# A change to a kernel

A Trainium2 kernel in Tile for eight cores. Each change is traced through the code before it is run; then its result is given, and at the end why.

## The inputs

From the reference program:

~~~python
kernel_name = 'mk_adj_ffn_d1_adj_r2_1264e5'
_drawn_inputs = setup_float32
def setup_float32(seed: int=0):
    np.random.seed(seed)
    _w = jnp.asarray
    def _rec_inputs():
        import jax
        import jax.numpy as jnp
        _gk = jax.random.key(0)
        x = -0.0002928 + 1 * jax.random.normal(jax.random.fold_in(_gk, 1), (4096, 256), jnp.float32)
        _w = (1.0 + jnp.arange(4096, dtype=jnp.float32)) ** (-0.5)
        _w = _w / _w.mean()
        _pij = jnp.clip(0.00390625 * _w[:, None] * _w[None, :], 0.0, 1.0)
        _a = jax.random.uniform(jax.random.fold_in(_gk, 2), (4096, 4096)) < _pij
        _a = jnp.logical_or(_a, jnp.swapaxes(_a, -1, -2))
        _a = jnp.logical_or(_a, jnp.eye(4096, dtype=bool))
        _af = _a.astype(jnp.float32)
        _af = _af * jax.random.uniform(jax.random.fold_in(_gk, 3), (4096, 4096), jnp.float32, 0.05, 5.41998)
        adj = _af
        return (x, adj)
    x, adj = _rec_inputs()
    def _L0_gnn_setup():
        import jax, jax.numpy as jnp
        import numpy as np
        N = 4096
        D = 256
        EPS = 1e-12
        key = jax.random.key(0)
        k1, k2 = jax.random.split(key)
        cur = jax.random.normal(k1, (N, D), dtype=jnp.float32)
        incidence_m = jax.random.normal(k2, (N, N), dtype=jnp.float32)
        return {'cur': cur, 'incidence_m': incidence_m}
    _L0_gnn_all = _L0_gnn_setup()
    _L0_gnn_in = {k: v for k, v in _L0_gnn_all.items() if k in ()}
    del _L0_gnn_all
    def _L0_ffn_setup():
        import jax, jax.numpy as jnp
        import numpy as np
        D = 256
        F = 1024
        E = 8
        K = 2
        B, S = (2, 2048)
        key = jax.random.key(0)
        ks = jax.random.split(key, 8)
        sd = 1.0 / np.sqrt(D)
        sf = 1.0 / np.sqrt(F)
        return {'x': jax.random.normal(ks[0], (B, S, D), dtype=jnp.float32), 'router_w': jax.random.uniform(ks[1], (D, E), jnp.float32, -sd, sd), 'router_b': jax.random.uniform(ks[2], (E,), jnp.float32, -sd, sd), 'w1': jax.random.uniform(ks[3], (E, D, F), jnp.float32, -sd, sd), 'b1': jax.random.uniform(ks[4], (E, F), jnp.float32, -sd, sd), 'w2': jax.random.uniform(ks[5], (E, F, D), jnp.float32, -sf, sf), 'b2': jax.random.uniform(ks[6], (E, D), jnp.float32, -sf, sf)}
    _L0_ffn_all = _L0_ffn_setup()
    _L0_ffn_in = {k: v for k, v in _L0_ffn_all.items() if k in ('router_w', 'router_b', 'w1', 'b1', 'w2', 'b2')}
    del _L0_ffn_all
    return {'x': x, 'adj': adj, 'L0_ffn_router_w': _L0_ffn_in['router_w'], 'L0_ffn_router_b': _L0_ffn_in['router_b'], 'L0_ffn_w1': _L0_ffn_in['w1'], 'L0_ffn_b1': _L0_ffn_in['b1'], 'L0_ffn_w2': _L0_ffn_in['w2'], 'L0_ffn_b2': _L0_ffn_in['b2']}
def setup_float32(seed=0):
    import zlib
    import numpy as np
    out = dict(_drawn_inputs(seed))
    spreads = {}
    factors = {'L0_ffn_b1': 5.751, 'L0_ffn_b2': 4.614}
    for name, (base, spread) in spreads.items():
        noise = np.random.default_rng([zlib.crc32(name.encode()), seed]).standard_normal(out[name].shape)
        drawn = base * np.exp(spread * noise) if base else spread * noise
        out[name] = jnp.asarray(drawn.astype(out[name].dtype))
    for name, factor in factors.items():
        out[name] = (out[name] * factor).astype(out[name].dtype)
    return out
def setup_inputs():
    return {k: jnp.asarray(v).astype(jnp.bfloat16) for k, v in setup_float32(0).items()}
~~~

## The kernel

This version passes the check below.

~~~python
from concourse import bass, mybir
from concourse.masks import make_identity
F32 = mybir.dt.float32
BF16 = mybir.dt.bfloat16
U32 = mybir.dt.uint32
ALU = mybir.AluOpType
ACTF = mybir.ActivationFunctionType
N, D, F, E = 4096, 256, 1024, 8
R = 512
NT = R // 128
NJ = N // 128
EPS = 1e-5
def input_shard_spec():
    return {"adj": (("core_a", "core_b", "hbm"), None)}
def kernel(tc, ins, outs):
    nc = tc.nc
    x, adj = ins["x"], ins["adj"]
    rw, rb = ins["L0_ffn_router_w"], ins["L0_ffn_router_b"]
    w1, b1, w2, b2 = ins["L0_ffn_w1"], ins["L0_ffn_b1"], ins["L0_ffn_w2"], ins["L0_ffn_b2"]
    out = outs[0]
    pid = nc.partition_id()
    from contextlib import ExitStack
    with ExitStack() as es:
        const = es.enter_context(tc.sbuf_pool(name="const", bufs=1))
        wk = es.enter_context(tc.sbuf_pool(name="wk", bufs=4))
        ident = const.tile([128, 128], BF16, name="ident")
        make_identity(nc, ident[:])
        iota8 = const.tile([128, 8], F32, name="iota8")
        nc.gpsimd.iota(iota8[:], pattern=[[1, 8]], base=0, channel_multiplier=0,
                       allow_small_or_imprecise_dtypes=True)
        eps_t = const.tile([128, 1], F32, name="eps_t")
        nc.vector.memset(eps_t[:], EPS)
        xs = []
        xv = x.rearrange("(k p) d -> p k d", p=128)
        adjT = const.tile([128, NJ, R], BF16, name="adjT")
        for c in range(8):
            xc = wk.tile([128, 4, D], BF16, name="xc", bufs=8)
            xs.append(xc)
            nc.scalar.dma_start(out=xc[:], in_=xv[:, 4 * c:4 * c + 4, :])
            nc.sync.dma_start_transpose(out=adjT[:, 4 * c:4 * c + 4, :], in_=adj[:, 512 * c:512 * (c + 1)])
        xown = const.tile([128, NT, D], BF16, name="xown")
        nc.sync.dma_start(out=xown[:], in_=x[bass.ds(pid * R, R), :].rearrange("(k p) d -> p k d", p=128))
        rw_sb = const.tile([128, 2, E], BF16, name="rw_sb")
        nc.sync.dma_start(out=rw_sb[:], in_=rw.rearrange("(c p) e -> p c e", p=128))
        rb_sb = const.tile([128, E], BF16, name="rb_sb")
        nc.sync.dma_start(out=rb_sb[:], in_=rb.rearrange("(o e) -> o e", o=1).to_broadcast([128, E]))
        b1_sb = const.tile([128, E, F // 128], BF16, name="b1_sb")
        with nc.allow_non_contiguous_dma("bias"):
            nc.sync.dma_start(out=b1_sb[:], in_=b1.rearrange("e (c p) -> p e c", p=128))
        b1_f = const.tile([128, E, F // 128], F32, name="b1_f")
        nc.vector.tensor_copy(b1_f[:], b1_sb[:])
        b2_sb = const.tile([E, D], BF16, name="b2_sb")
        nc.sync.dma_start(out=b2_sb[:], in_=b2[:, :])
        w1_sb = const.tile([128, E, 2, F], BF16, name="w1_sb")
        w2_sb = const.tile([128, E, F // 128, D], BF16, name="w2_sb")
        for e in range(E):
            nc.sync.dma_start(out=w1_sb[:, e], in_=w1[e].rearrange("(c p) f -> p c f", p=128))
            nc.sync.dma_start(out=w2_sb[:, e], in_=w2[e].rearrange("(c p) d -> p c d", p=128))
        cur = const.tile([128, NJ, D + 2], BF16, name="cur")
        nc.gpsimd.memset(cur[:, :, D:D + 2], 1.0)
        maskT = []
        for c in range(8):
            st = wk.tile([128, 4, 6], F32, name="st")
            mv = wk.tile([128, 4, 2], F32, name="mv")
            for q in range(4):
                nc.vector.bn_stats(out=st[:, q, :], in_=xs[c][:, q, :])
            for q in range(4):
                nc.vector.bn_aggr(out=mv[:, q, :], in_=st[:, q, :])
            sd = wk.tile([128, 4], F32, name="sd")
            nc.scalar.activation(sd[:], mv[:, :, 1], ACTF.Sqrt, bias=eps_t[:])
            rs = wk.tile([128, 4], F32, name="rs")
            nc.vector.reciprocal(rs[:], sd[:])
            for q in range(4):
                k = 4 * c + q
                nc.vector.tensor_scalar(cur[:, k, 0:D], xs[c][:, q, :], mv[:, q, 0:1], rs[:, q:q + 1],
                                        op0=ALU.subtract, op1=ALU.mult)
            mk = wk.tile([128, 4, R], BF16, name="mk", bufs=3)
            maskT.append(mk)
            nc.vector.tensor_scalar(mk[:], adjT[:, 4 * c:4 * c + 4, :], 0.0, None,
                                    op0=ALU.is_gt)
        x1 = const.tile([128, NT, D], F32, name="x1")
        xn = const.tile([128, NT, D], BF16, name="xn")
        xnT = const.tile([128, 2, R], BF16, name="xnT")
        comb = const.tile([128, NT, E], F32, name="comb")
        with tc.psum_pool(name="pg", bufs=1) as pg:
            pa = [pg.tile([128, D + 1], F32, name=f"pa{i}") for i in range(NT)]
            pm = [pg.tile([128, D + 1], F32, name=f"pm{i}") for i in range(NT)]
            for k in range(NJ):
                for i in range(NT):
                    nc.tensor.matmul(pa[i][:], lhsT=adjT[:, k, 128 * i:128 * i + 128], rhs=cur[:, k, 0:D + 1],
                                     start=(k == 0), stop=(k == NJ - 1))
                    nc.tensor.matmul(pm[i][:], lhsT=maskT[k // 4][:, k % 4, 128 * i:128 * i + 128], rhs=cur[:, k, 0:D + 1],
                                     start=(k == 0), stop=(k == NJ - 1))
            for i in range(NT):
                hd = wk.tile([128, 1], F32, name="hd")
                nc.scalar.activation(hd[:], pm[i][:, D:D + 1], ACTF.Sqrt)
                nc.vector.tensor_scalar_max(hd[:], hd[:], 1e-12)
                nc.vector.reciprocal(hd[:], hd[:])
                nm = wk.tile([128, D + 1], F32, name="nm")
                nc.scalar.activation(nm[:], pm[i][:], ACTF.Copy, scale=hd[:])
                nc.vector.tensor_tensor(nm[:], nm[:], pa[i][:], op=ALU.add)
                dg = wk.tile([128, 1], F32, name="dg")
                nc.vector.reciprocal(dg[:], nm[:, D:D + 1])
                nc.vector.scalar_tensor_tensor(x1[:, i, :], nm[:, 0:D], dg[:], xown[:, i, :],
                                               op0=ALU.mult, op1=ALU.add)
                st2 = wk.tile([128, 6], F32, name="st2")
                mv2 = wk.tile([128, 2], F32, name="mv2")
                nc.vector.bn_stats(out=st2[:], in_=x1[:, i, :])
                nc.vector.bn_aggr(out=mv2[:], in_=st2[:])
                sd2 = wk.tile([128, 1], F32, name="sd2")
                nc.scalar.activation(sd2[:], mv2[:, 1:2], ACTF.Sqrt, bias=eps_t[:])
                nc.vector.reciprocal(sd2[:], sd2[:])
                nc.vector.tensor_scalar(xn[:, i, :], x1[:, i, :], mv2[:, 0:1], sd2[:],
                                        op0=ALU.subtract, op1=ALU.mult)
        with tc.psum_pool(name="pf", bufs=2) as pf, tc.psum_pool(name="pt", bufs=2) as pt:
            for i in range(NT):
                tp = pt.tile([128, 2, 128], BF16, name="tp")
                for c in range(2):
                    nc.tensor.transpose(tp[:, c, :], xn[:, i, 128 * c:128 * c + 128], ident[:])
                nc.vector.tensor_copy(xnT[:, :, 128 * i:128 * i + 128], tp[:])
            combT = const.tile([E, R], BF16, name="combT")
            for i in range(NT):
                lp = pt.tile([128, E], F32, name="lp")
                for c in range(2):
                    nc.tensor.matmul(lp[:], lhsT=xnT[:, c, 128 * i:128 * i + 128], rhs=rw_sb[:, c, :],
                                     start=(c == 0), stop=(c == 1))
                lg = wk.tile([128, E], F32, name="lg")
                nc.vector.tensor_tensor(lg[:], lp[:], rb_sb[:], op=ALU.add)
                mx = wk.tile([128, 8], F32, name="mx")
                ix = wk.tile([128, 8], U32, name="ix")
                nc.vector.max(out=mx[:], in_=lg[:])
                nc.vector.max_index(ix[:], mx[:], lg[:])
                ixf = wk.tile([128, 2], F32, name="ixf")
                nc.vector.tensor_copy(ixf[:], ix[:, 0:2])
                df = wk.tile([128, 1], F32, name="df")
                nc.vector.tensor_tensor(df[:], mx[:, 0:1], mx[:, 1:2], op=ALU.subtract)
                g = wk.tile([128, 2], F32, name="g")
                nc.scalar.activation(g[:, 0:1], df[:], ACTF.Sigmoid)
                nc.scalar.activation(g[:, 1:2], df[:], ACTF.Sigmoid, scale=-1.0)
                t2 = wk.tile([128, E], F32, name="t2")
                nc.vector.tensor_scalar(t2[:], iota8[:], ixf[:, 1:2], g[:, 1:2], op0=ALU.is_equal, op1=ALU.mult)
                t1 = wk.tile([128, E], F32, name="t1")
                nc.vector.tensor_scalar(t1[:], iota8[:], ixf[:, 0:1], g[:, 0:1], op0=ALU.is_equal, op1=ALU.mult)
                nc.vector.tensor_tensor(comb[:, i, :], t1[:], t2[:], op=ALU.add)
                cb = wk.tile([128, E], BF16, name="cb")
                nc.vector.tensor_copy(cb[:], comb[:, i, :])
                ct = pt.tile([E, 128], BF16, name="ct", tag="tp")
                nc.tensor.transpose(ct[:], cb[:], ident[:])
                nc.vector.tensor_copy(combT[:, 128 * i:128 * i + 128], ct[:])
            acc = const.tile([128, NT, D], F32, name="acc")
            for i in range(NT):
                bp = pf.tile([128, D], F32, name="bp", tag="yp")
                nc.tensor.matmul(bp[:], lhsT=combT[:, 128 * i:128 * i + 128], rhs=b2_sb[:], start=True, stop=True)
                nc.vector.tensor_tensor(acc[:, i, :], bp[:], x1[:, i, :], op=ALU.add)
            for e in range(E):
                hT = wk.tile([128, F // 128, R], BF16, name="hT", bufs=2)
                for f in range(F // 128):
                    hp = pf.tile([128, R], F32, name="hp")
                    for c in range(2):
                        nc.tensor.matmul(hp[:], lhsT=w1_sb[:, e, c, 128 * f:128 * f + 128], rhs=xnT[:, c, :],
                                         start=(c == 0), stop=(c == 1))
                    nc.scalar.activation(hT[:, f, :], hp[:], ACTF.Relu, bias=b1_f[:, e, f:f + 1])
                for i in range(NT):
                    yp = pf.tile([128, D], F32, name="yp")
                    for f in range(F // 128):
                        nc.tensor.matmul(yp[:], lhsT=hT[:, f, 128 * i:128 * i + 128], rhs=w2_sb[:, e, f, :],
                                         start=(f == 0), stop=(f == F // 128 - 1))
                    nc.vector.scalar_tensor_tensor(acc[:, i, :], yp[:], comb[:, i, e:e + 1], acc[:, i, :],
                                                   op0=ALU.mult, op1=ALU.add)
        mine = const.tile([128, NT * D], BF16, name="mine")
        nc.vector.tensor_copy(mine[:], acc[:].rearrange("p k d -> p (k d)"))
        every = const.tile([128, 8, NT * D], BF16, name="every")
        with tc.collective(replica_groups=[list(range(8))], shared_outs=[every[:]], sems=1) as cc:
            (recv,) = cc.sems
            cc.remote_dma_broadcast_einops(every[:], mine[:], remote_sem=recv, repeat="R p f -> S p R f")
            cc.wait_inc(recv, 16, acquire=[every[:]])
        ov = out.rearrange("(r k p) d -> p r k d", p=128, k=NT)
        for r in range(8):
            nc.sync.dma_start(out=ov[:, r], in_=every[:, r, :].rearrange("p (k d) -> p k d", k=NT))
~~~

## The check

Each version is built for the chip and then run in the instruction-level simulator with its race detector on. The run must end, and the outputs must be finite and agree with the reference within bounds. A version can fail by a data race, a semaphore race, a deadlock, NaN or inf, wrong values, a read of memory that it has not written, or a refusal by the build. The simulator fills memory that was never written with NaN and refuses most reads of bytes that still belong to an earlier tile. Tile gives a tile its slot at its first write; tiles of one tag take their slots in the order in which the code first writes them, while other ready work may be reordered; a deadlock over slots is found when the kernel is built. The race detector takes semaphore waits and drains, with what follows from them, as order. Queue order serves between TensorE's matmuls and transposes, except in the row-tile case below; on another engine it does not order a compute instruction's write after an earlier compute instruction's read, whatever the distance. It also counts as data races, when nothing orders them, two engines on one PSUM bank and 32-partition quadrant, reads included; two matmuls from different row tiles of one tiling mode into one bank and quadrant; and two Pool instructions in which different Q7 cores both read or both write the same 16 partitions, the cores being counted from each operand's start partition. A wait on an engine's compute instruction covers its earlier compute instructions. Most reads of SBUF or PSUM bytes last written under another tensor's name are refused, padding included.

## Change 1, to the kernel above

~~~diff
--- before.py
+++ after.py
@@ -1,15 +1,22 @@
+from contextlib import ExitStack
 from concourse import bass, mybir
-from concourse.masks import make_identity
+from concourse.masks import make_identity, make_upper_triangular
 F32 = mybir.dt.float32
 BF16 = mybir.dt.bfloat16
 U32 = mybir.dt.uint32
+I32 = mybir.dt.int32
 ALU = mybir.AluOpType
 ACTF = mybir.ActivationFunctionType
+AX = mybir.AxisListType
 N, D, F, E = 4096, 256, 1024, 8
 R = 512
 NT = R // 128
 NJ = N // 128
+NF = F // 128
 EPS = 1e-5
+CAP = 192
+NS = E * CAP
+NB = NS // 128
 def input_shard_spec():
     return {"adj": (("core_a", "core_b", "hbm"), None)}
 def kernel(tc, ins, outs):
@@ -19,160 +26,320 @@
     w1, b1, w2, b2 = ins["L0_ffn_w1"], ins["L0_ffn_b1"], ins["L0_ffn_w2"], ins["L0_ffn_b2"]
     out = outs[0]
     pid = nc.partition_id()
-    from contextlib import ExitStack
     with ExitStack() as es:
         const = es.enter_context(tc.sbuf_pool(name="const", bufs=1))
         wk = es.enter_context(tc.sbuf_pool(name="wk", bufs=4))
-        ident = const.tile([128, 128], BF16, name="ident")
-        make_identity(nc, ident[:])
-        iota8 = const.tile([128, 8], F32, name="iota8")
-        nc.gpsimd.iota(iota8[:], pattern=[[1, 8]], base=0, channel_multiplier=0,
-                       allow_small_or_imprecise_dtypes=True)
-        eps_t = const.tile([128, 1], F32, name="eps_t")
-        nc.vector.memset(eps_t[:], EPS)
+        ps = es.enter_context(tc.psum_pool(name="ps", bufs=2))
+        gst = es.enter_context(ExitStack())
+        gn = gst.enter_context(tc.sbuf_pool(name="gn", bufs=1))
+        xv = x.rearrange("(k p) d -> p k d", p=128)
+        adjT = gn.tile([128, NJ, R], BF16, name="adjT")
         xs = []
-        xv = x.rearrange("(k p) d -> p k d", p=128)
-        adjT = const.tile([128, NJ, R], BF16, name="adjT")
-        for c in range(8):
-            xc = wk.tile([128, 4, D], BF16, name="xc", bufs=8)
+        def load_x(c):
+            xc = gn.tile([128, 4, D], BF16, name="xc", bufs=8)
             xs.append(xc)
             nc.scalar.dma_start(out=xc[:], in_=xv[:, 4 * c:4 * c + 4, :])
-            nc.sync.dma_start_transpose(out=adjT[:, 4 * c:4 * c + 4, :], in_=adj[:, 512 * c:512 * (c + 1)])
+        def load_adj(h, c, n):
+            nc.sync.dma_start_transpose(out=adjT[:, n * c:n * c + n, 256 * h:256 * h + 256],
+                                        in_=adj[256 * h:256 * h + 256, 128 * n * c:128 * n * (c + 1)])
+        for c in range(8):
+            load_x(c)
+        for c in range(8):
+            load_adj(0, c, 4)
+        for c in range(2):
+            load_adj(1, c, 16)
         xown = const.tile([128, NT, D], BF16, name="xown")
         nc.sync.dma_start(out=xown[:], in_=x[bass.ds(pid * R, R), :].rearrange("(k p) d -> p k d", p=128))
         rw_sb = const.tile([128, 2, E], BF16, name="rw_sb")
         nc.sync.dma_start(out=rw_sb[:], in_=rw.rearrange("(c p) e -> p c e", p=128))
         rb_sb = const.tile([128, E], BF16, name="rb_sb")
         nc.sync.dma_start(out=rb_sb[:], in_=rb.rearrange("(o e) -> o e", o=1).to_broadcast([128, E]))
-        b1_sb = const.tile([128, E, F // 128], BF16, name="b1_sb")
-        with nc.allow_non_contiguous_dma("bias"):
-            nc.sync.dma_start(out=b1_sb[:], in_=b1.rearrange("e (c p) -> p e c", p=128))
-        b1_f = const.tile([128, E, F // 128], F32, name="b1_f")
-        nc.vector.tensor_copy(b1_f[:], b1_sb[:])
+        b1_n = const.tile([E * NF, 128], BF16, name="b1_n")
+        nc.sync.dma_start(out=b1_n[:], in_=b1.rearrange("e (c p) -> (e c) p", p=128))
         b2_sb = const.tile([E, D], BF16, name="b2_sb")
         nc.sync.dma_start(out=b2_sb[:], in_=b2[:, :])
-        w1_sb = const.tile([128, E, 2, F], BF16, name="w1_sb")
-        w2_sb = const.tile([128, E, F // 128, D], BF16, name="w2_sb")
+        w1_sb = [const.tile([128, 2, F], BF16, name=f"w1_{e}") for e in range(E)]
+        w2_sb = [const.tile([128, NF, D], BF16, name=f"w2_{e}") for e in range(E)]
         for e in range(E):
-            nc.sync.dma_start(out=w1_sb[:, e], in_=w1[e].rearrange("(c p) f -> p c f", p=128))
-            nc.sync.dma_start(out=w2_sb[:, e], in_=w2[e].rearrange("(c p) d -> p c d", p=128))
-        cur = const.tile([128, NJ, D + 2], BF16, name="cur")
+            nc.sync.dma_start(out=w1_sb[e][:], in_=w1[e].rearrange("(c p) f -> p c f", p=128))
+            nc.sync.dma_start(out=w2_sb[e][:], in_=w2[e].rearrange("(c p) d -> p c d", p=128))
+        ident = const.tile([128, 128], BF16, name="ident")
+        make_identity(nc, ident[:])
+        upper = const.tile([128, 128], BF16, name="upper")
+        make_upper_triangular(nc, upper[:], val=1.0, diag=True)
+        ones = const.tile([128, 128], BF16, name="ones")
+        nc.gpsimd.memset(ones[:], 1.0)
+        iota8 = const.tile([128, E], F32, name="iota8")
+        nc.gpsimd.iota(iota8[:], pattern=[[1, E]], base=0, channel_multiplier=0,
+                       allow_small_or_imprecise_dtypes=True)
+        iotas = const.tile([128, 2 * CAP], BF16, name="iotas")
+        nc.gpsimd.iota(iotas[:, 0:CAP], pattern=[[1, CAP]], base=1, channel_multiplier=0,
+                       allow_small_or_imprecise_dtypes=True)
+        nc.gpsimd.iota(iotas[:, CAP:CAP + 64], pattern=[[1, 64]], base=129, channel_multiplier=0,
+                       allow_small_or_imprecise_dtypes=True)
+        nc.gpsimd.iota(iotas[:, CAP + 64:2 * CAP], pattern=[[1, 128]], base=1, channel_multiplier=0,
+                       allow_small_or_imprecise_dtypes=True)
+        mhalf = const.tile([128, 4], F32, name="mhalf")
+        nc.gpsimd.memset(mhalf[:], -0.5)
+        half = const.tile([128, 1], F32, name="half")
+        nc.gpsimd.memset(half[:], 0.5)
+        warm = const.tile([128, 1], F32, name="warm")
+        nc.scalar.activation(warm[:], half[:], ACTF.Sigmoid)
+        cur = gn.tile([128, NJ, D + 2], BF16, name="cur")
         nc.gpsimd.memset(cur[:, :, D:D + 2], 1.0)
-        maskT = []
-        for c in range(8):
+        x1 = const.tile([128, NT, D], F32, name="x1")
+        xn = const.tile([128, NT, D], BF16, name="xn")
+        xnT = const.tile([128, 2, R], BF16, name="xnT")
+        comb = const.tile([128, NT, E], F32, name="comb")
+        combT = const.tile([E, R], BF16, name="combT")
+        sel = const.tile([128, NT, E], BF16, name="sel")
+        posp = const.tile([128, NT, E], F32, name="posp")
+        P = [const.tile([128, NS], BF16, name=f"P{k}") for k in range(NT)]
+        G = const.tile([128, NB, R], BF16, name="G")
+        ysb = const.tile([128, NB, D], BF16, name="ysb")
+        b1_f = const.tile([128, E * NF], F32, name="b1_f")
+        def norm_chunk(c):
             st = wk.tile([128, 4, 6], F32, name="st")
             mv = wk.tile([128, 4, 2], F32, name="mv")
             for q in range(4):
                 nc.vector.bn_stats(out=st[:, q, :], in_=xs[c][:, q, :])
             for q in range(4):
                 nc.vector.bn_aggr(out=mv[:, q, :], in_=st[:, q, :])
-            sd = wk.tile([128, 4], F32, name="sd")
-            nc.scalar.activation(sd[:], mv[:, :, 1], ACTF.Sqrt, bias=eps_t[:])
+            ve = wk.tile([128, 4], F32, name="ve")
+            nc.gpsimd.tensor_scalar(ve[:], mv[:, :, 1], EPS, None, op0=ALU.add)
             rs = wk.tile([128, 4], F32, name="rs")
-            nc.vector.reciprocal(rs[:], sd[:])
+            nc.gpsimd.tensor_tensor(rs[:], ve[:], mhalf[:], op=ALU.pow)
+            nb = wk.tile([128, 4], F32, name="nb")
+            nc.vector.scalar_tensor_tensor(nb[:], mv[:, :, 0], -1.0, rs[:], op0=ALU.mult, op1=ALU.mult)
             for q in range(4):
                 k = 4 * c + q
-                nc.vector.tensor_scalar(cur[:, k, 0:D], xs[c][:, q, :], mv[:, q, 0:1], rs[:, q:q + 1],
-                                        op0=ALU.subtract, op1=ALU.mult)
-            mk = wk.tile([128, 4, R], BF16, name="mk", bufs=3)
-            maskT.append(mk)
-            nc.vector.tensor_scalar(mk[:], adjT[:, 4 * c:4 * c + 4, :], 0.0, None,
-                                    op0=ALU.is_gt)
-        x1 = const.tile([128, NT, D], F32, name="x1")
-        xn = const.tile([128, NT, D], BF16, name="xn")
-        xnT = const.tile([128, 2, R], BF16, name="xnT")
-        comb = const.tile([128, NT, E], F32, name="comb")
-        with tc.psum_pool(name="pg", bufs=1) as pg:
-            pa = [pg.tile([128, D + 1], F32, name=f"pa{i}") for i in range(NT)]
-            pm = [pg.tile([128, D + 1], F32, name=f"pm{i}") for i in range(NT)]
-            for k in range(NJ):
+                nc.scalar.activation(cur[:, k, 0:D], xs[c][:, q, :], ACTF.Identity,
+                                     bias=nb[:, q:q + 1], scale=rs[:, q:q + 1])
+        def mask_chunk(k, n, lo, w):
+            mk = gn.tile([128, n, w], BF16, name="mk", bufs=4)
+            nc.vector.tensor_scalar(mk[:], adjT[:, k:k + n, lo:lo + w], 0.0, None, op0=ALU.is_gt)
+            return mk
+        def gnn_mm(pa, pm, k, i, mk):
+            nc.tensor.matmul(pa[:], lhsT=adjT[:, k, 128 * i:128 * i + 128], rhs=cur[:, k, 0:D + 1],
+                             start=(k == 0), stop=(k == NJ - 1))
+            nc.tensor.matmul(pm[:], lhsT=mk, rhs=cur[:, k, 0:D + 1],
+                             start=(k == 0), stop=(k == NJ - 1))
+        def post(i, pa, pm):
+            hd = wk.tile([128, 2], F32, name="hd")
+            nc.vector.tensor_copy(hd[:, 0:1], pm[:, D:D + 1])
+            nc.gpsimd.tensor_tensor(hd[:, 1:2], hd[:, 0:1], half[:], op=ALU.pow)
+            nc.vector.tensor_scalar_max(hd[:, 1:2], hd[:, 1:2], 1e-12)
+            nc.vector.reciprocal(hd[:, 1:2], hd[:, 1:2])
+            nm = wk.tile([128, D + 1], F32, name="nm", bufs=2)
+            nc.scalar.activation(nm[:], pm[:], ACTF.Copy, scale=hd[:, 1:2])
+            nc.vector.tensor_tensor(nm[:], nm[:], pa[:], op=ALU.add)
+            dg = wk.tile([128, 1], F32, name="dg")
+            nc.vector.reciprocal(dg[:], nm[:, D:D + 1])
+            nc.vector.scalar_tensor_tensor(x1[:, i, :], nm[:, 0:D], dg[:], xown[:, i, :],
+                                           op0=ALU.mult, op1=ALU.add)
+            st2 = wk.tile([128, 6], F32, name="st2")
+            mv2 = wk.tile([128, 3], F32, name="mv2")
+            nc.vector.bn_stats(out=st2[:], in_=x1[:, i, :])
+            nc.vector.bn_aggr(out=mv2[:, 0:2], in_=st2[:])
+            nc.vector.tensor_scalar_add(mv2[:, 1:2], mv2[:, 1:2], EPS)
+            nc.gpsimd.tensor_tensor(mv2[:, 2:3], mv2[:, 1:2], mhalf[:, 0:1], op=ALU.pow)
+            nc.vector.tensor_scalar(xn[:, i, :], x1[:, i, :], mv2[:, 0:1], mv2[:, 2:3],
+                                    op0=ALU.subtract, op1=ALU.mult)
+        def build_P(k, r):
+            pp = posp[:, k, :]
+            if r:
+                ppr = wk.tile([128, E], F32, name="ppr")
+                nc.vector.tensor_scalar_add(ppr[:], pp, float(-r * CAP))
+                pp = ppr[:]
+            for e in range(E):
+                io = iotas[:, (e % 2) * CAP:(e % 2) * CAP + CAP]
+                nc.vector.tensor_scalar(P[k][:, e * CAP:(e + 1) * CAP], io, pp[:, e:e + 1], None,
+                                        op0=ALU.is_equal)
+            Pw = wk.tile([128, NS], BF16, name="Pw", bufs=2)
+            for e in range(E):
+                nc.gpsimd.tensor_scalar(Pw[:, e * CAP:(e + 1) * CAP], P[k][:, e * CAP:(e + 1) * CAP],
+                                        comb[:, k, e:e + 1], None, op0=ALU.mult)
+            return Pw
+        def build_G(k, Pw):
+            for h in range(2):
+                gp = ps.tile([128, 6, 128], BF16, name="gp", tag="s")
+                for b in range(6):
+                    bb = 6 * h + b
+                    nc.tensor.transpose(gp[:, b, :], Pw[:, 128 * bb:128 * bb + 128], ident[:])
+                nc.any.tensor_copy(G[:, 6 * h:6 * h + 6, 128 * k:128 * k + 128], gp[:])
+        def route(k):
+            tp = ps.tile([128, 2, 128], BF16, name="tp", tag="s")
+            for c in range(2):
+                nc.tensor.transpose(tp[:, c, :], xn[:, k, 128 * c:128 * c + 128], ident[:])
+            nc.vector.tensor_copy(xnT[:, :, 128 * k:128 * k + 128], tp[:])
+            lp = ps.tile([128, E], F32, name="lp", tag="s")
+            for c in range(2):
+                nc.tensor.matmul(lp[:], lhsT=xnT[:, c, 128 * k:128 * k + 128], rhs=rw_sb[:, c, :],
+                                 start=(c == 0), stop=(c == 1))
+            lg = wk.tile([128, E], F32, name="lg")
+            nc.vector.tensor_tensor(lg[:], lp[:], rb_sb[:], op=ALU.add)
+            mx = wk.tile([128, 8], F32, name="mx")
+            ix = wk.tile([128, 8], U32, name="ix")
+            nc.vector.max(out=mx[:], in_=lg[:])
+            nc.vector.max_index(ix[:], mx[:], lg[:])
+            ixf = wk.tile([128, 2], F32, name="ixf")
+            nc.vector.tensor_copy(ixf[:], ix[:, 0:2])
+            df = wk.tile([128, 1], F32, name="df")
+            nc.vector.tensor_tensor(df[:], mx[:, 0:1], mx[:, 1:2], op=ALU.subtract)
+            g = wk.tile([128, 2], F32, name="g")
+            nc.scalar.activation(g[:, 0:1], df[:], ACTF.Sigmoid)
+            nc.scalar.activation(g[:, 1:2], df[:], ACTF.Sigmoid, scale=-1.0)
+            o2 = wk.tile([128, E], F32, name="o2")
+            nc.vector.tensor_scalar(o2[:], iota8[:], ixf[:, 1:2], None, op0=ALU.is_equal)
+            nc.vector.scalar_tensor_tensor(sel[:, k, :], iota8[:], ixf[:, 0:1], o2[:],
+                                           op0=ALU.is_equal, op1=ALU.add)
+            rp = ps.tile([128, E], F32, name="rp", tag="s")
+            for kk in range(k):
+                nc.tensor.matmul(rp[:], lhsT=ones[:], rhs=sel[:, kk, :], start=(kk == 0), stop=False)
+            nc.tensor.matmul(rp[:], lhsT=upper[:], rhs=sel[:, k, :], start=(k == 0), stop=True)
+            nc.vector.tensor_tensor(posp[:, k, :], rp[:], sel[:, k, :], op=ALU.mult)
+            t1 = wk.tile([128, E], F32, name="t1")
+            nc.vector.tensor_scalar(t1[:], iota8[:], ixf[:, 0:1], g[:, 0:1], op0=ALU.is_equal, op1=ALU.mult)
+            nc.vector.scalar_tensor_tensor(comb[:, k, :], o2[:], g[:, 1:2], t1[:], op0=ALU.mult, op1=ALU.add)
+        def route_rest(k):
+            cb = wk.tile([128, E], BF16, name="cb")
+            nc.gpsimd.tensor_copy(cb[:], comb[:, k, :])
+            ct = ps.tile([E, 128], BF16, name="ct", tag="s")
+            nc.tensor.transpose(ct[:], cb[:], ident[:])
+            nc.scalar.copy(combT[:, 128 * k:128 * k + 128], ct[:])
+        Pws = [None] * NT
+        bt = ps.tile([128, E * NF], BF16, name="bt", tag="s")
+        nc.tensor.transpose(bt[:], b1_n[:], ident[0:E * NF, 0:E * NF])
+        nc.scalar.copy(b1_f[:], bt[:])
+        with tc.psum_pool(name="pg", bufs=6) as pg:
+            acc4 = [pg.tile([128, D + 1], F32, name="g") for _ in range(4)]
+            for c in range(8):
+                norm_chunk(c)
+                mk = mask_chunk(4 * c, 4, 0, 256)
+                for q in range(4):
+                    k = 4 * c + q
+                    for i in range(2):
+                        gnn_mm(acc4[2 * i], acc4[2 * i + 1], k, i, mk[:, q, 128 * i:128 * i + 128])
+            for i in range(2):
+                post(i, acc4[2 * i], acc4[2 * i + 1])
+                route(i)
+                Pws[i] = build_P(i, 0)
+                route_rest(i)
+            for i in range(2, NT):
+                pa = pg.tile([128, D + 1], F32, name="g")
+                pm = pg.tile([128, D + 1], F32, name="g")
+                for c in range(4):
+                    mk = mask_chunk(8 * c, 8, 128 * i, 128)
+                    for q in range(8):
+                        gnn_mm(pa, pm, 8 * c + q, i, mk[:, q, :])
+                post(i, pa, pm)
+                if i < NT - 1:
+                    route(i)
+                    Pws[i] = build_P(i, 0)
+                    route_rest(i)
+                    build_G(0, Pws[0])
+                    build_G(1, Pws[1])
+        gst.close()
+        late = es.enter_context(tc.sbuf_pool(name="late", bufs=1, reuse_waits="tile"))
+        pf = es.enter_context(tc.psum_pool(name="pf", bufs=2, reuse_waits="tile"))
+        route(NT - 1)
+        tot = ps.tile([128, E], F32, name="tot", tag="s")
+        for k in range(NT):
+            nc.tensor.matmul(tot[:], lhsT=ones[:], rhs=sel[:, k, :], start=(k == 0), stop=(k == NT - 1))
+        mxc = const.tile([128, 1], I32, name="mxc")
+        nc.vector.tensor_reduce(mxc[:], tot[:], axis=AX.X, op=ALU.max)
+        Pws[NT - 1] = build_P(NT - 1, 0)
+        route_rest(NT - 1)
+        build_G(2, Pws[2])
+        def gather(q):
+            xgT = late.tile([128, 2, 2 * CAP], BF16, name="xgT", bufs=2)
+            for c in range(2):
+                xg = pf.tile([128, 2 * CAP], F32, name="xg")
+                for k in range(NT):
+                    nc.tensor.matmul(xg[:], lhsT=xn[:, k, 128 * c:128 * c + 128],
+                                     rhs=P[k][:, 2 * CAP * q:2 * CAP * (q + 1)],
+                                     start=(k == 0), stop=(k == NT - 1))
+                if c == 0:
+                    nc.vector.tensor_copy(xgT[:, c, :], xg[:])
+                else:
+                    nc.scalar.copy(xgT[:, c, :], xg[:])
+            return xgT
+        def layer1(q, xgT):
+            hT = late.tile([128, NF, 2 * CAP], BF16, name="hT", bufs=2)
+            for j in range(2):
+                e = 2 * q + j
+                for f in range(NF):
+                    if f % 2 == 0:
+                        hp = pf.tile([128, 2, CAP], F32, name="hp")
+                    for c in range(2):
+                        nc.tensor.matmul(hp[:, f % 2, :], lhsT=w1_sb[e][:, c, 128 * f:128 * f + 128],
+                                         rhs=xgT[:, c, CAP * j:CAP * (j + 1)], start=(c == 0), stop=(c == 1))
+                    dst = hT[:, f, CAP * j:CAP * (j + 1)]
+                    bias = b1_f[:, e * NF + f:e * NF + f + 1]
+                    if f % 2 == 0:
+                        nc.scalar.activation(dst, hp[:, 0, :], ACTF.Relu, bias=bias)
+                    else:
+                        nc.vector.tensor_scalar(dst, hp[:, 1, :], bias, 0.0, op0=ALU.add, op1=ALU.max)
+            return hT
+        def layer2(q, hT):
+            for b in range(3):
+                yp = pf.tile([128, D], F32, name="yp")
+                if b == 1:
+                    for f in range(NF):
+                        for j in range(2):
+                            nc.tensor.matmul(yp[64 * j:64 * j + 64, :],
+                                             lhsT=hT[:, f, 128 + 64 * j:192 + 64 * j],
+                                             rhs=w2_sb[2 * q + j][:, f, :], start=(f == 0), stop=(f == NF - 1))
+                else:
+                    j = b // 2
+                    for f in range(NF):
+                        nc.tensor.matmul(yp[:], lhsT=hT[:, f, 256 * j:256 * j + 128],
+                                         rhs=w2_sb[2 * q + j][:, f, :], start=(f == 0), stop=(f == NF - 1))
+                if b == 1:
+                    nc.vector.tensor_copy(ysb[:, 3 * q + b, :], yp[:])
+                else:
+                    nc.scalar.copy(ysb[:, 3 * q + b, :], yp[:])
+        def experts(between):
+            xgT = gather(0)
+            for q in range(E // 2):
+                hT = layer1(q, xgT)
+                if q < E // 2 - 1:
+                    xgT = gather(q + 1)
+                between(q)
+                layer2(q, hT)
+        load = nc.values_load(mxc[0:1, 0:1], min_val=0, max_val=R)
+        with tc.If(load > CAP):
+            for r in range(1, -(-R // CAP)):
+                for k in range(NT):
+                    Pw = build_P(k, r)
+                    build_G(k, Pw)
+                experts(lambda q: None)
                 for i in range(NT):
-                    nc.tensor.matmul(pa[i][:], lhsT=adjT[:, k, 128 * i:128 * i + 128], rhs=cur[:, k, 0:D + 1],
-                                     start=(k == 0), stop=(k == NJ - 1))
-                    nc.tensor.matmul(pm[i][:], lhsT=maskT[k // 4][:, k % 4, 128 * i:128 * i + 128], rhs=cur[:, k, 0:D + 1],
-                                     start=(k == 0), stop=(k == NJ - 1))
-            for i in range(NT):
-                hd = wk.tile([128, 1], F32, name="hd")
-                nc.scalar.activation(hd[:], pm[i][:, D:D + 1], ACTF.Sqrt)
-                nc.vector.tensor_scalar_max(hd[:], hd[:], 1e-12)
-                nc.vector.reciprocal(hd[:], hd[:])
-                nm = wk.tile([128, D + 1], F32, name="nm")
-                nc.scalar.activation(nm[:], pm[i][:], ACTF.Copy, scale=hd[:])
-                nc.vector.tensor_tensor(nm[:], nm[:], pa[i][:], op=ALU.add)
-                dg = wk.tile([128, 1], F32, name="dg")
-                nc.vector.reciprocal(dg[:], nm[:, D:D + 1])
-                nc.vector.scalar_tensor_tensor(x1[:, i, :], nm[:, 0:D], dg[:], xown[:, i, :],
-                                               op0=ALU.mult, op1=ALU.add)
-                st2 = wk.tile([128, 6], F32, name="st2")
-                mv2 = wk.tile([128, 2], F32, name="mv2")
-                nc.vector.bn_stats(out=st2[:], in_=x1[:, i, :])
-                nc.vector.bn_aggr(out=mv2[:], in_=st2[:])
-                sd2 = wk.tile([128, 1], F32, name="sd2")
-                nc.scalar.activation(sd2[:], mv2[:, 1:2], ACTF.Sqrt, bias=eps_t[:])
-                nc.vector.reciprocal(sd2[:], sd2[:])
-                nc.vector.tensor_scalar(xn[:, i, :], x1[:, i, :], mv2[:, 0:1], sd2[:],
-                                        op0=ALU.subtract, op1=ALU.mult)
-        with tc.psum_pool(name="pf", bufs=2) as pf, tc.psum_pool(name="pt", bufs=2) as pt:
-            for i in range(NT):
-                tp = pt.tile([128, 2, 128], BF16, name="tp")
-                for c in range(2):
-                    nc.tensor.transpose(tp[:, c, :], xn[:, i, 128 * c:128 * c + 128], ident[:])
-                nc.vector.tensor_copy(xnT[:, :, 128 * i:128 * i + 128], tp[:])
-            combT = const.tile([E, R], BF16, name="combT")
-            for i in range(NT):
-                lp = pt.tile([128, E], F32, name="lp")
-                for c in range(2):
-                    nc.tensor.matmul(lp[:], lhsT=xnT[:, c, 128 * i:128 * i + 128], rhs=rw_sb[:, c, :],
-                                     start=(c == 0), stop=(c == 1))
-                lg = wk.tile([128, E], F32, name="lg")
-                nc.vector.tensor_tensor(lg[:], lp[:], rb_sb[:], op=ALU.add)
-                mx = wk.tile([128, 8], F32, name="mx")
-                ix = wk.tile([128, 8], U32, name="ix")
-                nc.vector.max(out=mx[:], in_=lg[:])
-                nc.vector.max_index(ix[:], mx[:], lg[:])
-                ixf = wk.tile([128, 2], F32, name="ixf")
-                nc.vector.tensor_copy(ixf[:], ix[:, 0:2])
-                df = wk.tile([128, 1], F32, name="df")
-                nc.vector.tensor_tensor(df[:], mx[:, 0:1], mx[:, 1:2], op=ALU.subtract)
-                g = wk.tile([128, 2], F32, name="g")
-                nc.scalar.activation(g[:, 0:1], df[:], ACTF.Sigmoid)
-                nc.scalar.activation(g[:, 1:2], df[:], ACTF.Sigmoid, scale=-1.0)
-                t2 = wk.tile([128, E], F32, name="t2")
-                nc.vector.tensor_scalar(t2[:], iota8[:], ixf[:, 1:2], g[:, 1:2], op0=ALU.is_equal, op1=ALU.mult)
-                t1 = wk.tile([128, E], F32, name="t1")
-                nc.vector.tensor_scalar(t1[:], iota8[:], ixf[:, 0:1], g[:, 0:1], op0=ALU.is_equal, op1=ALU.mult)
-                nc.vector.tensor_tensor(comb[:, i, :], t1[:], t2[:], op=ALU.add)
-                cb = wk.tile([128, E], BF16, name="cb")
-                nc.vector.tensor_copy(cb[:], comb[:, i, :])
-                ct = pt.tile([E, 128], BF16, name="ct", tag="tp")
-                nc.tensor.transpose(ct[:], cb[:], ident[:])
-                nc.vector.tensor_copy(combT[:, 128 * i:128 * i + 128], ct[:])
-            acc = const.tile([128, NT, D], F32, name="acc")
-            for i in range(NT):
-                bp = pf.tile([128, D], F32, name="bp", tag="yp")
-                nc.tensor.matmul(bp[:], lhsT=combT[:, 128 * i:128 * i + 128], rhs=b2_sb[:], start=True, stop=True)
-                nc.vector.tensor_tensor(acc[:, i, :], bp[:], x1[:, i, :], op=ALU.add)
-            for e in range(E):
-                hT = wk.tile([128, F // 128, R], BF16, name="hT", bufs=2)
-                for f in range(F // 128):
-                    hp = pf.tile([128, R], F32, name="hp")
-                    for c in range(2):
-                        nc.tensor.matmul(hp[:], lhsT=w1_sb[:, e, c, 128 * f:128 * f + 128], rhs=xnT[:, c, :],
-                                         start=(c == 0), stop=(c == 1))
-                    nc.scalar.activation(hT[:, f, :], hp[:], ACTF.Relu, bias=b1_f[:, e, f:f + 1])
-                for i in range(NT):
-                    yp = pf.tile([128, D], F32, name="yp")
-                    for f in range(F // 128):
-                        nc.tensor.matmul(yp[:], lhsT=hT[:, f, 128 * i:128 * i + 128], rhs=w2_sb[:, e, f, :],
-                                         start=(f == 0), stop=(f == F // 128 - 1))
-                    nc.vector.scalar_tensor_tensor(acc[:, i, :], yp[:], comb[:, i, e:e + 1], acc[:, i, :],
-                                                   op0=ALU.mult, op1=ALU.add)
-        mine = const.tile([128, NT * D], BF16, name="mine")
-        nc.vector.tensor_copy(mine[:], acc[:].rearrange("p k d -> p (k d)"))
-        every = const.tile([128, 8, NT * D], BF16, name="every")
+                    op = pf.tile([128, D], F32, name="op", tag="yp")
+                    for b in range(NB):
+                        nc.tensor.matmul(op[:], lhsT=G[:, b, 128 * i:128 * i + 128], rhs=ysb[:, b, :],
+                                         start=(b == 0), stop=(b == NB - 1))
+                    nc.vector.tensor_tensor(x1[:, i, :], x1[:, i, :], op[:], op=ALU.add)
+            for k in range(NT):
+                Pws[k] = build_P(k, 0)
+                build_G(k, Pws[k])
+        def between(q):
+            if q == 0:
+                build_G(3, Pws[3])
+        mine = const.tile([128, NT, D], BF16, name="mine")
+        experts(between)
+        for i in range(NT):
+            op = pf.tile([128, D], F32, name="op", tag="yp")
+            nc.tensor.matmul(op[:], lhsT=combT[:, 128 * i:128 * i + 128], rhs=b2_sb[:], start=True, stop=False)
+            for b in range(NB):
+                nc.tensor.matmul(op[:], lhsT=G[:, b, 128 * i:128 * i + 128], rhs=ysb[:, b, :],
+                                 start=False, stop=(b == NB - 1))
+            nc.vector.tensor_tensor(mine[:, i, :], x1[:, i, :], op[:], op=ALU.add)
+        every = late.tile([128, 8, NT * D], BF16, name="every")
         with tc.collective(replica_groups=[list(range(8))], shared_outs=[every[:]], sems=1) as cc:
             (recv,) = cc.sems
-            cc.remote_dma_broadcast_einops(every[:], mine[:], remote_sem=recv, repeat="R p f -> S p R f")
+            cc.remote_dma_broadcast_einops(every[:], mine[:].rearrange("p k d -> p (k d)"), remote_sem=recv,
+                                           repeat="R p f -> S p R f")
             cc.wait_inc(recv, 16, acquire=[every[:]])
         ov = out.rearrange("(r k p) d -> p r k d", p=128, k=NT)
         for r in range(8):
~~~

### Trace

1. The diff, hunk by hunk.
 - Imports and constants: `make_upper_triangular`, I32, AX, NF=8, CAP=192, NS=1536, NB=12.
 - Pools: `ps` (PSUM, 2 bufs, tag "s"), `gn` (SBUF, closed at `gst.close()`).
 - Loads: adjT is filled by eight transposes for rows 0-255 and two for 256-511. Weights are split per expert; b1 is loaded as [64,128].
 - Constants: upper, ones, iotas, mhalf, half, warm.
 - Norm uses Pool `pow`; the masks are built in chunks (`mk`, 4 slots).
 - New helpers: `build_P`, `build_G`, `route`, `route_rest`, with tiles P[k], G, ysb, and `Pw` in `wk` with bufs=2.
 - GNN: pool `pg`, 6 bufs, tag "g".
 - Experts: pools `late` and `pf` (tags xg, hp, yp), then a `tc.If(load > CAP)`, then the main expert pass.
 - `mine` is written by the last add; `every` moves to `late`.

2. PSUM space. During the GNN, ps takes 2 banks and pg takes 6, so 8. Afterwards ps takes 2 and pf takes 3 tags x 2 = 6, so 8 again. The widest tiles are gp at 6·128·2 = 1536 B and xg/hp at 384·4 = 1536 B, each inside one 2 KiB bank.

3. SBUF space. const holds w1 and w2 at 32 KiB each, P 12 KiB, G 12 KiB, ysb 6 KiB, x1 4 KiB and about 12 KiB of the rest. gn holds adjT 32 KiB, xc 16 KiB, mk 8 KiB, cur 16.1 KiB. With wk the sum stays under about 200 KiB, of some 208 KiB. late (3 + 12 + 16 KiB) replaces gn.

4. GNN values. For h=0, c=0..7 each transpose fills 4 k-blocks; for h=1, c=0..1 fills 16 each, so all 32 k-blocks and 512 rows are covered. acc4 takes tiles g0..g3; i=2 takes g4, g5; i=3 takes the slots of g0, g1, freed by `post(0)`. The mask for i=2, c=1 reads k=8..15, columns 256..383, and `gnn_mm` receives `mk[:, q, :]` for k=8c+q. Indices agree. Pool reads `hd[:, 0:1]`, which VectorE copied out of PSUM first, so Pool has no PSUM operand. ScalarE's affine form gives rs·x − mean·rs, which equals the earlier norm.

5. Routing positions. `rp` sums `ones` over earlier tiles plus the upper-triangular sum of tile k, an inclusive count from 1; times sel it is 0 for unselected tokens. Even experts compare with 1..192; odd ones with 129..192 then 1..128. All are integers at most 256, exact in BF16. The odd order is only a permutation, and P and G share it. Unused slots have zero rows in Pw, so their finite yp has no effect.

6. Is `hp` safe with two groups in one bank? f=0 runs c=0,1 and closes; f=1 then starts. By the Trainium skill (PSUM), a starting matmul clears bits of the bank, not data, and group f=0 needs no further accumulation. Both halves belong to one tile, whose accesses by different engines Tile orders by bank.

7. `layer2`, b=1: columns 128:192 go to partitions 0-63 with expert 2q's weights, and 192:256 to partitions 64-127 with expert 2q+1's. Each group opens at f=0 in its own two quadrants, so neither clears the other's bits. These are column tiles with the same full rows, not row tiles.

8. Does the `Pw` tag with two slots deadlock? First writes: Pws[0] in slot 0, Pws[1] in slot 1, then Pws[2] in `build_P(2, 0)`. The third needs the release of Pws[0], whose readers are in `build_G(0, Pws[0])`, later in the code. Between them stands `route_rest(2)`: its Pool copy of `cb` needs only comb, and its `ct` takes a slot of tag "s" in order. Nothing there depends on the third Pw. That ready work can go ahead, the transposes of Pws[0] then run, and the slot is freed. Pws[3] needs Pws[1], whose `build_G(1, ...)` stands earlier. No cycle.

9. The conditional block. `for r in range(1, -(-R // CAP))`: ceil(512/192)=3, so r=1,2. While tracing, the body always runs in Python: four `build_P` for r=1, four for r=2, then
`Pws[k] = build_P(k, 0)` for k=0..3. That is twelve new `Pw` tiles, and the Python list now names the last four of them.
After the block, `between(0)` calls `build_G(3, Pws[3])`, which emits `nc.tensor.transpose(gp[:, b, :], Pw[:, ...], ident[:])`. Which tile is read? The one created inside the If, because `Pws[3]` was rebound. The only writes of that tile are the `nc.gpsimd.tensor_scalar(Pw[:, ...` instructions inside the If.

10. So with the branch not taken, who writes the bytes under that name? Nobody. The original tile, written before the If by `Pws[NT - 1] = build_P(NT - 1, 0)`, has no later reader left at all. If slots alternate, the twelfth tile of the block lands in slot 1, where the original Pws[3] also lay, so the values could even coincide. The bytes still were last written under the earlier tile, and for most readers the check refuses exactly such a read. If it lands in slot 0, the bytes are those of Pws[2], also another tile.

11. Is the branch taken? `load` is the largest of eight expert counts in a core's 512 rows. The mean is 512·2/8 = 128. Random spread is near sqrt(512·0.25·0.75) = 9.8. Logits have deviation near 0.036·16 = 0.58, and the router bias is within ±0.0625 (only b1 and b2 are scaled up), worth perhaps 10 to 20 tokens. A largest count of 150 to 175 is expected, below 192. For the fault to hide, all eight cores would have to exceed 192. The other tensors written in the If do not share the fault: P[k], G, x1 and ysb are const tiles with writes outside it, gp, xgT, hT, xg, hp, yp and op are made afresh after it, and ppr is not read after it.

12. Remaining places, briefly. `mxc` is written by a max into I32, then loaded as a register; whether the builder objects to a max into an integer is not shown, and a max accumulates no rounding. The final group opens with a K=8 matmul and continues with K=128 into the same bank; these are not two row tiles of one tiling mode. `every` sits in `late`, over old gn bytes, and is listed in `shared_outs` and acquired after `wait_inc(recv, 16, ...)`. `mine` is fully written for i=0..3 before the send.

13. Weighing. The slot order in step 8 closes. The one firm finding is steps 9 and 10: the name `Pws[3]` is rebound during tracing of a branch that the data most likely skips, and the transposes in `build_G(3, Pws[3])` then read a tile that this run never wrote. The forecast is a refused read of another tile's bytes in the simulator. What could spare it is a load above 192 on every core, which is improbable.

Verdict before the run: it reads memory that it has not written, or goes out of bounds (chance of passing: 17 in 100).

### Result

The version passed the check.

## Why change 1 passed

A near version was refused by the build:

~~~text
ValueError: Not enough space for pool "wk" with 49.6875 kb per partition, max_allocated=0 in MemoryType.SB. There was 33.6875 kb per partition left
Pool allocated at kernel.py:39
~~~

From that version to this one:

~~~diff
--- before.py
+++ after.py
@@ -31,9 +31,11 @@
         wk = es.enter_context(tc.sbuf_pool(name="wk", bufs=4))
         ps = es.enter_context(tc.psum_pool(name="ps", bufs=2))
+        gst = es.enter_context(ExitStack())
+        gn = gst.enter_context(tc.sbuf_pool(name="gn", bufs=1))
         xv = x.rearrange("(k p) d -> p k d", p=128)
-        adjT = const.tile([128, NJ, R], BF16, name="adjT")
+        adjT = gn.tile([128, NJ, R], BF16, name="adjT")
         xs = []
         def load_x(c):
-            xc = wk.tile([128, 4, D], BF16, name="xc", bufs=8)
+            xc = gn.tile([128, 4, D], BF16, name="xc", bufs=8)
             xs.append(xc)
             nc.scalar.dma_start(out=xc[:], in_=xv[:, 4 * c:4 * c + 4, :])
@@ -84,5 +86,5 @@
         warm = const.tile([128, 1], F32, name="warm")
         nc.scalar.activation(warm[:], half[:], ACTF.Sigmoid)
-        cur = const.tile([128, NJ, D + 2], BF16, name="cur")
+        cur = gn.tile([128, NJ, D + 2], BF16, name="cur")
         nc.gpsimd.memset(cur[:, :, D:D + 2], 1.0)
         x1 = const.tile([128, NT, D], F32, name="x1")
@@ -115,5 +117,5 @@
                                      bias=nb[:, q:q + 1], scale=rs[:, q:q + 1])
         def mask_chunk(k, n, lo, w):
-            mk = wk.tile([128, n, w], BF16, name="mk", bufs=4)
+            mk = gn.tile([128, n, w], BF16, name="mk", bufs=4)
             nc.vector.tensor_scalar(mk[:], adjT[:, k:k + n, lo:lo + w], 0.0, None, op0=ALU.is_gt)
             return mk
@@ -238,4 +240,6 @@
                     build_G(0, Pws[0])
                     build_G(1, Pws[1])
+        gst.close()
+        late = es.enter_context(tc.sbuf_pool(name="late", bufs=1, reuse_waits="tile"))
         pf = es.enter_context(tc.psum_pool(name="pf", bufs=2, reuse_waits="tile"))
         route(NT - 1)
@@ -249,5 +253,5 @@
         build_G(2, Pws[2])
         def gather(q):
-            xgT = wk.tile([128, 2, 2 * CAP], BF16, name="xgT", bufs=2)
+            xgT = late.tile([128, 2, 2 * CAP], BF16, name="xgT", bufs=2)
             for c in range(2):
                 xg = pf.tile([128, 2 * CAP], F32, name="xg")
@@ -262,5 +266,5 @@
             return xgT
         def layer1(q, xgT):
-            hT = wk.tile([128, NF, 2 * CAP], BF16, name="hT", bufs=2)
+            hT = late.tile([128, NF, 2 * CAP], BF16, name="hT", bufs=2)
             for j in range(2):
                 e = 2 * q + j
@@ -332,5 +336,5 @@
                                  start=False, stop=(b == NB - 1))
             nc.vector.tensor_tensor(mine[:, i, :], x1[:, i, :], op[:], op=ALU.add)
-        every = const.tile([128, 8, NT * D], BF16, name="every")
+        every = late.tile([128, 8, NT * D], BF16, name="every")
         with tc.collective(replica_groups=[list(range(8))], shared_outs=[every[:]], sems=1) as cc:
             (recv,) = cc.sems
~~~

The printed fault is space, and the rule comes from the message: pools alive together must fit one partition. The near version asked 49.6875 KiB for `wk` with 33.6875 left, 16 KiB short. Its `const` held adjT (32 KiB), `cur` (16.125) and `every` (16); its `wk` held `xc` (16), `mk` (8), `xgT` (3) and `hT` (12), all live to the end.

Here `wk` drops by 39 KiB to 10.6875, `const` by 64.125, and `gn` adds 72.125. The peak is 15 KiB inside the near version's limit. `gst.close()` before `late` keeps it there: `late` needs 3 + 12 + 16 = 31 KiB, less than `gn` gave back. The closing is sound because the last adjT, `cur`, `xc` and `mk` readers stand in the GNN loops above it.

The other delicate place is `build_G(3, Pws[3])` after the If, which rebinds `Pws[3]`. Whichever way the branch goes, `build_P(3, 0)` yields the same values from the same posp and comb. The block makes 4 + 4 + 4 = 12 `Pw` tiles; with two slots used in turn, old and new fourth tile share one. The pass fits either a branch taken on every core or an accepted read of that slot; no printed line says which happened.

On a chip. No chip run of this version is shown, and a pass in the simulator leaves that open.

The trace in hindsight. Step 10's refusal or step 11's untaken branch must be wrong, and the pass does not tell which. Step 10 noted that with alternating slots the twelfth tile lands in the slot of the original `Pws[3]` and that the values could coincide, then wrote "for most readers the check refuses exactly such a read" without asking whether the transposes in `build_G` are such readers. Whether two tiles of one pool, one tag and one `name="Pw"` in one slot count as different names was assumed. The printed call `Pws[k] = build_P(k, 0)` repeats the earlier call with unchanged inputs, and 12 is even, so with alternating slots the code restores the same bytes. Its alternative, slot 0, needs an order other than alternation and was not derived.

Step 11 estimated a load below 192 from assumed spreads, with no measured count; which arm ran is not shown. Step 13 rested on both. Step 3 summed space to "under about 200 KiB" and agrees with the message's figures; it also saw that `late` replaces `gn`, which is what makes room. Step 5 slipped in an axis: unused slots are zero columns of Pw, which the transposes turn into zero rows of G; its conclusion stands. Step 8's finding of no deadlock held.

To carry over. When a conditional arm rebinds a tile that is read after the join, look at which instruction reads it before taking the read for refused: the check refuses most reads of another tile's bytes, not all. When pools are split by phase, add up the peak of each phase from the tiles' bytes.
